# A change to a kernel

A Trainium2 kernel in raw Bass. Each change is traced through the code before it is run; then its result is given, and at the end why.

## The inputs

From the reference program:

~~~python
kernel_name = 'mk_adaln_ffn_d2_seqx_r8_36c87a'
~~~

The reference program's inputs, by name, type and shape:

~~~text
x: float32 [128, 32, 256]
itok_B_0_7: int32 [128]
L0_cond_weights: float32 [8, 32, 32]
L0_ffn_Wg: float32 [256, 4]
L0_ffn_bg: float32 [4]
L0_ffn_W1: float32 [4, 256, 1024]
L0_ffn_W2: float32 [4, 1024, 256]
L1_cond_Wg: float32 [256, 1024]
L1_cond_Wu: float32 [256, 1024]
L1_cond_Wd: float32 [1024, 256]
L1_cond_Ag: float32 [8, 256, 16]
L1_cond_Bg: float32 [8, 16, 1024]
L1_cond_Au: float32 [8, 256, 16]
L1_cond_Bu: float32 [8, 16, 1024]
L1_cond_Ad: float32 [8, 1024, 16]
L1_cond_Bd: float32 [8, 16, 256]
L1_ffn_weight: float32 [256, 256]
L1_ffn_scale_weight: float32 [256]
L1_ffn_bias: float32 [256]
~~~

## The kernel

This version passes the check below. Parts that the changes do not touch are left out, as marked.

~~~python
import concourse.bass as bass
from concourse import mybir
from contextlib import ExitStack
import numpy as np
P = 128
TOK, D, HID = 4096, 256, 1024
G = TOK // P
E, CAP = 4, 1024
Q = CAP // P
KD, KH = D // P, HID // P
BT = 512
GB = BT // P
NB0, NB1 = E * CAP // BT, TOK // BT
NAD = 8
C = 6
SB = BT // 32
# ... lines 17 to 43 left out
def adaln_moe_lora(nc, A, outT):
# ... lines 45 to 48 left out
    x1_rows = nc.dram_tensor("x1_rows", (TOK + P, D), f32).ap()
    b_rows = nc.dram_tensor("b_rows", (2 * P, ROWB), f32).ap()
    ctx = ExitStack()
    with ctx:
# ... lines 53 to 60 left out
        def sem(name):
            return ctx.enter_context(nc.semaphore(name))
        def packed(name, widths, dt):
            t, at, views = sb(name, [P, sum(widths.values())], dt), 0, {}
# ... lines 65 to 71 left out
        ident, iota, before, restart = vf["ident"], vf2["iota"], vf2["before"], vf2["restart"]
# ... lines 73 to 78 left out
        ident_r = sb("ident_r", [P, P], f32r)
        warm = sb("warm", [P, 1], f32)
        adapter_mask, sample_at = before, vi["sample"]
# ... lines 82 to 115 left out
        w1, w2 = two("w1", [P, KD, HID]), two("w2", [P, KH, D])
        w1_raw, w2_raw = sb("w1_raw", [P, KD, HID], f32), sb("w2_raw", [P, KH, D], f32)
# ... lines 118 to 127 left out
        xs = [two(f"xs{i}", [P, KD, BT]) for i in range(2)]
        hid = [two(f"hid{i}", [P, BT]) for i in range(4)]
        hf = [sb(f"hf{i}", [P, BT], f32) for i in range(2)]
# ... lines 131 to 154 left out
        goes_is, sample_id = sb("goes_is", [P, P], bf16), sb("sample_id", [P, P], bf16)
# ... lines 156 to 183 left out
        x1_sb = [sb(f"x1_sb{i}", [P, GB, D], f32) for i in range(2)]
# ... lines 185 to 195 left out
        bank = [ctx.enter_context(nc.psum_tensor(f"bank{i}", [P, BT], f32)) for i in range(8)]
        def y_at(b, q):
            if b == NB0 - 1:
                return bank[4 + q][:, 0:D]
            return bank[2 + 2 * (b % 2) + q // 2][:, (q % 2) * D:(q % 2 + 1) * D]
        pack_in, pack2_in = sem("pack_in"), sem("pack2_in")
        xT_in = [sem(f"xT_in{i}") for i in range(8)]
        x_in = [sem(f"x_in{i}") for i in range(8)]
        fold_w_in, raw0_in, raw1_in = sem("fold_w_in"), sem("raw0_in"), sem("raw1_in")
        flat_out = [sem(f"flat_out{i}") for i in range(4)]
        x1_init, spare_out = sem("x1_init"), sem("spare_out")
        zeroed = sem("zeroed")
        z_mm, z_ev, z_tr, z_in = sem("z_mm"), sem("z_ev"), sem("z_tr"), sem("z_in")
        mix_rows, mixed = sem("mix_rows"), sem("mixed")
        logit_mm, logit_ev, logit_tr = sem("logit_mm"), sem("logit_ev"), sem("logit_tr")
        fold_in, item_mm, item_ev = sem("fold_in"), sem("item_mm"), sem("item_ev")
        ident_in = sem("ident_in")
        hi0, lo0 = sem("hi0"), sem("lo0")
        hi1, lo1 = sem("hi1"), sem("lo1")
        hi1_late, lo1_late = sem("hi1_late"), sem("lo1_late")
        chain = sem("chain")
        asked, counted = sem("asked"), sem("counted")
        ranks_in, ranked = sem("ranks_in"), sem("ranked")
        prob_in, vals_own, vals_in = sem("prob_in"), sem("vals_own"), sem("vals_in")
        route_in, route_mm, route_out = sem("route_in"), sem("route_mm"), sem("route_out")
        gathered, scattered = [sem(f"gathered{i}") for i in range(GB)], sem("scattered")
        up0, gelu0, hi_0, hid0, down0 = sem("up0"), sem("gelu0"), sem("hi_0"), sem("hid0"), sem("down0")
        xsT, xs_hi, xs_lo = sem("xsT"), sem("xs_hi"), sem("xs_lo")
# ... lines 224 to 229 stand in the diff
                                                         sem("phi1"), sem("hid1"), sem("down1"))
        v_mm, v_ev, v_hi, v_lo = sem("v_mm"), sem("v_ev"), sem("v_hi"), sem("v_lo")
        acc1, out_ev = sem("acc1"), sem("out_ev")
        out_done = [sem(f"out_done{i}") for i in range(2)]
        b_out, packed_in, placed, ids_mm, ids_in = (sem("b_out"), sem("packed_in"), sem("placed"), sem("ids_mm"),
                                                    sem("ids_in"))
        b_in = [sem(f"b_in{i}") for i in range(2)]
        a_in = sem("a_in")
        SPLITS = [(raw[n], w) for n, w in (("wg", wg), ("wu", wu), ("ag", ag), ("au", au), ("wd", wd), ("bd", bd))]
        NPLAIN = 4
        LATE_SPLITS = [(raw[n], w) for n, w in (("bg", bg), ("bu", bu), ("ad", ad))]
        def pieces(t):
            n = max(1, 1024 // t.shape[2])
            return [slice(a, min(a + n, t.shape[1])) for a in range(0, t.shape[1], n)]
        NP1 = sum(len(pieces(r)) for r, _ in SPLITS)
# ... lines 245 to 252 stand in the diff
            mine = range(side * SB // 2, (side + 1) * SB // 2)
            to = [queue.value_load(sample_at[0:1, t * SB + i:t * SB + i + 1], min_val=0, max_val=TOK // 32 - 1) for i in mine]
            for k in range(KD):
                queue.wait_ge(out_ev, KD * t + k + 1)
                for i, s_ in zip(mine, to):
                    queue.dma_start(out_v[:, k, bass.ds(s_, 1), :], out_sb[1][:, k, i * 32:(i + 1) * 32].unsqueeze(1)
                                    ).then_inc(out_done[1], 16)
        block = ctx.enter_context(nc.Block())
        @block.sync
        def _(sp):
            xT_v = A["xT"].rearrange("(k p) n -> p k n", p=P)
            x_v = A["x"].rearrange("(g p) d -> p g d", p=P)
            sp.dma_start(pack_i[:, :], A["pack_i"]).then_inc(pack_in, 16)
            sp.dma_start(pack_f[:, :], A["pack_f"]).then_inc(pack_in, 16)
            for i in range(8):
                sp.dma_start(xT[i][:, :, :], xT_v[:, :, i * BT:(i + 1) * BT]).then_inc(xT_in[i], 16)
                if i == 0:
                    sp.dma_start(pack_f2[:, :], A["pack_f2"]).then_inc(pack2_in, 16)
            sp.wait_ge(xT_in[5], 16)
            for i in range(8):
                sp.dma_start(x_sb[:, i * GB:(i + 1) * GB, :], x_v[:, i * GB:(i + 1) * GB, :]).then_inc(x_in[i], 16)
            sp.wait_ge(x_in[5], 16)
            for dst, src in ((wfT, A["wfT"]), (wdT, A["wdT"]), (bdT, A["bdT"])):
                sp.dma_start(dst[:, :, :], src.rearrange("(k p) n -> p k n", p=P)).then_inc(fold_w_in, 16)
            def load_expert(e, done):
                sp.dma_start(w1_raw[:, :, :], A["L0_ffn_W1"][e].rearrange("(k p) n -> p k n", p=P)).then_inc(done, 16)
                sp.dma_start(w2_raw[:, :, :], A["L0_ffn_W2"][e].rearrange("(k p) n -> p k n", p=P)).then_inc(done, 16)
            sp.wait_ge(x_in[7], 16)
            load_expert(0, raw0_in)
            sp.wait_ge(zeroed, 2)
            for rows in (x1_rows, flat_rows):
                sp.dma_start(rows[TOK:TOK + P, :], zeros[:, :]).then_inc(spare_out, 16)
            sp.wait_ge(x_in[7], 16)
            for n, src in (("wg", A["L1_cond_Wg"]), ("wu", A["L1_cond_Wu"]), ("ag", A["ag_all"]), ("au", A["au_all"])):
                sp.dma_start(raw[n][:, :, :], src.rearrange("(k p) n -> p k n", p=P)).then_inc(raw1_in, 16)
            flat_v = flat_rows[0:TOK].rearrange("(g p) d -> p g d", p=P)
            for i in range(8):
                sp.wait_ge(item_ev, (i + 1) * GB)
                sp.dma_start(flat_v[:, i * GB:(i + 1) * GB, :], flat_st[i % 4][:, :, :]).then_inc(flat_out[i % 4], 16)
            for n, src in (("bg", A["bg_all"]), ("bu", A["bu_all"]), ("ad", A["ad_all"])):
                sp.dma_start(raw[n][:, :, :], src.rearrange("(k p) n -> p k n", p=P)).then_inc(raw1_in, 16)
            for e in range(1, E):
                if e == 1:
                    sp.wait_ge(lo0, 4)
                else:
                    sp.wait_ge(w1_new, KH * (e - 1))
                    sp.wait_ge(w2_new, KH * (e - 1))
                load_expert(e, raw0_in)
                if e == 1:
                    sp.wait_ge(gathered[GB - 1], 32)
                    for i in range(4):
                        r = slice(i * TOK // 4, (i + 1) * TOK // 4)
                        sp.dma_start(x1_rows[r, :], A["x"][r, :]).then_inc(x1_init, 16)
                    sp.wait_ge(lo1, NP1)
                    sp.wait_ge(lo1_late, 3)
# ... lines 308 to 313 stand in the diff
                    s_ = sp.value_load(sample_at[0:1, t * SB + i:t * SB + i + 1], min_val=0, max_val=TOK // 32 - 1)
                    sp.dma_start(out_v[:, :, bass.ds(s_, 1), :], out_sb[t % 2][:, :, i * 32:(i + 1) * 32].unsqueeze(2)
                                 ).then_inc(out_done[t % 2], 16)
            last_stores(sp, 0)
            sp.wait_ge(out_done[0], 16 * SB * NB1 // 2)
            sp.wait_ge(out_done[1], 16 * SB * (NB1 // 2 - 1 + KD))
        @block.gpsimd
        def _(pool):
# ... lines 322 to 328 left out
            for r, (hi, lo) in ((w1_raw, w1), (w2_raw, w2)):
                for a in pieces(r):
                    n += 1
                    pool.wait_ge(hi0, n)
                    pool.tensor_tensor(lo[:, a, :], r[:, a, :], hi[:, a, :].bitcast(f32), ALU.subtract).then_inc(lo0, 1)
# ... lines 334 to 339 left out
            pool.tensor_tensor(prob_rest[:, :, :], prob[:, :, :], vals[:, :, :, 3], ALU.subtract).then_inc(vals_own, 1)
# ... lines 341 to 343 left out
            pool.tensor_tensor(vals[:, :, :, 5], prob_rest[:, :, :], vals[:, :, :, 4], ALU.subtract).then_inc(vals_in, 1)
            n = 0
            for r, (hi, lo) in SPLITS:
                for a in pieces(r):
                    n += 1
                    pool.wait_ge(hi1, n)
                    pool.tensor_tensor(lo[:, a, :], r[:, a, :], hi[:, a, :].bitcast(f32), ALU.subtract).then_inc(lo1, 1)
# ... lines 351 to 360 left out
            def scatter(b):
                e, half = b // 2, b % 2
                if b:
                    pool.wait_ge(scattered, 16 * GB * b)
                for q in range(GB):
                    pool.wait_ge(y_out, GB * b + q + 1)
                    pool.indirect_dma_start(
                        out=x1_rows[:, :],
                        out_offset=bass.IndirectOffsetOnAxis(ap=slot_row[:, e, half * GB + q:half * GB + q + 1], axis=0),
                        in_=y_sb[half][:, q, :], in_offset=None, compute_op=ALU.add).then_inc(scattered, 16)
# ... lines 371 to 381 left out
                    scatter(b - 1)
            def gather_b(t):
                if t >= 2:
                    pool.wait_ge(acc1, t - 1)
                pool.indirect_dma_start(
                    out=b_pair[t % 2][:, :].bitcast(f32), out_offset=None, in_=b_rows[:, :],
                    in_offset=bass.IndirectOffsetOnAxis(ap=b_row[:, t:t + 1], axis=0)).then_inc(b_in[t % 2], 16)
# ... lines 389 to 399 stand in the diff
                gather_b(t)
            scatter(NB0 - 1)
            pool.wait_ge(scattered, 16 * GB * NB0)
            pool.wait_ge(ids_in, 5)
            for t in range(2):
                gather_x1(t)
            for t in range(2, NB1):
# ... lines 407 to 409 left out
        def _(act):
            act.wait_ge(pack_in, 32)
            act.activation(ident_r[:, :], ident, ACT.Copy).then_inc(ident_in, 1)
            for h in range(2):
# ... lines 414 to 416 left out
                act.activation(zT[:, :], bank[2 + 5 * h][:, :], ACT.Copy).then_inc(z_ev, 1)
                if h == 0:
                    act.wait_ge(mix_rows, 1)
                    act.wait_ge(zeroed, 2)
                    for s in range(2):
                        r = slice(32 * s, 32 * s + 32)
                        act.activation(mix[r, :, r], mix_row[r, :, :], ACT.Copy).then_inc(mixed, 1)
            for h in range(2):
                act.wait_ge(logit_mm, h + 1)
                act.activation(logitT[:, h, :], bank[5 + h][:, :], ACT.Copy).then_inc(logit_ev, 1)
            for n in range(ITEMS):
                act.wait_ge(item_mm, n + 1)
                src = bank[n % 4]
                if n < G:
                    if n >= 4 * GB and n % GB == 0:
                        act.wait_ge(flat_out[n // GB % 4], 16 * (n // GB // 4))
# ... lines 433 to 439 left out
                if n == ROWS_BEFORE_SPLITS:
                    act.wait_ge(raw0_in, 32)
                    for r, (hi, lo) in ((w1_raw, w1), (w2_raw, w2)):
                        for a in pieces(r):
                            act.activation(hi[:, a, :], r[:, a, :], ACT.Copy).then_inc(hi0, 1)
                if n == G - 1:
# ... lines 446 to 449 left out
                    for r, (hi, lo) in SPLITS[:NPLAIN]:
                        for a in pieces(r):
                            act.activation(hi[:, a, :], r[:, a, :], ACT.Copy).then_inc(hi1, 1)
            act.wait_ge(item_ev, ITEMS)
            for r, (hi, lo) in SPLITS[NPLAIN:]:
                for a in pieces(r):
                    act.activation(hi[:, a, :], r[:, a, :], ACT.Copy).then_inc(hi1, 1)
            act.wait_ge(raw1_in, 112)
            for r, (hi, lo) in LATE_SPLITS:
                act.activation(hi[:, :, :], r[:, :, :], ACT.Copy).then_inc(hi1_late, 1)
            act.activation(warm[:, :], cols[:, 0:1], ACT.Gelu)
# ... lines 461 to 501 stand in the diff
                    at_ = act.value_load(pair_at[0:1, bass.ds(2 * t + i, 1)], min_val=0, max_val=P - RANK)
                    r = slice(i * RANK, (i + 1) * RANK)
                    act.activation(a_pair[par][:, :, 0:3, r],
                                   a_all[0][:, :, bass.ds(at_, RANK)].bitcast(f32).unsqueeze(2).to_broadcast(
                                       [P, 2 * KD + KH, 3, RANK]), ACT.Copy)
                    last = act.activation(a_pair[par][:, :, 3, r], a_all[1][:, :, bass.ds(at_, RANK)].bitcast(f32), ACT.Copy)
                last.then_inc(a_in, 1)
# ... lines 509 to 515 stand in the diff
                act.activation(x1T[par][:, k, :], bank[7][:, :], ACT.Copy)
                act.activation(x1s[par][0][:, k, :], bank[7][:, :], ACT.Copy).then_inc(x1_act, 1)
            def steps1(t, par, first, last):
                for h in range(KH):
                    s = KH * t + h
                    act.wait_ge(gate1, s + 1)
                    if not (first and h < 2):
                        act.wait_ge(prod1, s - 1)
# ... lines 524 to 530 left out
            for k in range(KD):
                act.wait_ge(x1_t, k + 1)
                act.activation(x1s[0][0][:, k, :], bank[4 + k][:, :], ACT.Copy).then_inc(x1_act, 1)
# ... lines 534 to 545 left out
        def _(dve):
# ... lines 547 to 655 left out
            def route_make(e, part, parts=4):
                g = slice(part * G // parts, (part + 1) * G // parts)
                n = G // parts
                link(dve.tensor_tensor(onehot_q[:, g, :], over(pos_q[:, e, g], Q),
                                       iota_b[:, 0:Q].unsqueeze(1).to_broadcast([P, n, Q]), ALU.is_equal))
                dve.tensor_tensor(slotted[:, g, :, :], over(onehot_q[:, g, :], C),
                                  vals[:, e, g, :].unsqueeze(2).to_broadcast([P, n, Q, C]), ALU.mult)
                dve.tensor_tensor(onehot_r[:, g, :], over(pos_r[:, e, g], P),
                                  iota_b[:, :].unsqueeze(1).to_broadcast([P, n, P]), ALU.is_equal).then_inc(route_in, 1)
            def route_read(e):
                dve.wait_ge(route_mm, e + 1)
                link(dve.tensor_copy(routed[:, :, :], bank[7][:, 0:Q * C].rearrange("p (q c) -> p q c", c=C)))
                link(dve.scalar_tensor_tensor(route_t[:, 0, :], routed[:, :, 1], float(P), routed[:, :, 0], ALU.mult, ALU.add))
                link(dve.tensor_scalar(route_t[:, 1, :], routed[:, :, 2], -1.0, 1.0, ALU.mult, ALU.add))
                link(dve.scalar_tensor_tensor(slot_row[:, e, :], route_t[:, 1, :], cols[:, 1:2], route_t[:, 0, :], ALU.mult, ALU.add))
                link(dve.tensor_tensor(route_t[:, 2, :], routed[:, :, 3], routed[:, :, 4], ALU.add))
                dve.tensor_tensor(slot_p[:, e, :], route_t[:, 2, :], routed[:, :, 5], ALU.add).then_inc(route_out, 1)
# ... lines 673 to 675 left out
            def slots_lo(b, k, src):
                dve.wait_ge(xs_hi, KD * b + k + 1)
                hi, lo = xs[b % 2]
                dve.tensor_tensor(lo[:, k, :], src[:, :], hi[:, k, :].bitcast(f32), ALU.subtract).then_inc(xs_lo, 1)
            n_new = 0
            def new_lo(lo, hi, r, done):
                nonlocal n_new
                n_new += 1
                dve.wait_ge(nw_hi, n_new)
                dve.tensor_tensor(lo, r, hi.bitcast(f32), ALU.subtract).then_inc(done, 1)
            def count_adapters():
                link(dve.tensor_copy(sample_f[:, :], vi["sample"]))
                link(dve.tensor_tensor(adapters[:, :, :], sample_f[:, :].unsqueeze(1).to_broadcast([P, NAD, P]),
                                       over(vf2_iota8, P), ALU.is_equal))
                link(dve.tensor_reduce(left[:, 0, :], adapters[:, :, :], AX.X, ALU.add))
                link(dve.tensor_scalar(left[:, 0, :], left[:, 0, :], float(NAD), None, ALU.mult))
            def rank_samples():
                link(dve.tensor_tensor(adapters[:, 0, :], sample_f[:, :], ident, ALU.mult))
                link(dve.tensor_reduce(own_id[:, :], adapters[:, 0, :], AX.X, ALU.add))
                dve.tensor_scalar(adapter_is[:, :], vf2_iota8, own_id[:, :], None, ALU.is_equal)
                link(dve.scalar_tensor_tensor(adapters[:, 0, :], sample_f[:, :], own_id[:, :], before, ALU.is_equal, ALU.mult))
                link(dve.tensor_reduce(sample_rank[:, :], adapters[:, 0, :], AX.X, ALU.add))
                dve.tensor_copy(order[:, 0, :], vf2_iota8)
                dve.tensor_scalar(order[:, 1, :], vf2_iota8, -1.0, None, ALU.mult)
                link(dve.tensor_scalar(sample_rank[:, :], sample_rank[:, :], float(NAD), None, ALU.mult))
            def choose_pair(t):
                link(dve.tensor_tensor(keys[:, 0, :], order[:, 0, :], left[:, t, :], ALU.add))
                link(dve.tensor_tensor(keys[:, 1, :], order[:, 1, :], left[:, t, :], ALU.subtract))
                link(dve.tensor_reduce(ends[:, :], keys[:, :, :], AX.X, ALU.max))
                link(dve.tensor_tensor(pair_is[:, t, :, :], keys[:, :, :], over(ends[:, :], NAD), ALU.is_equal))
                link(dve.scalar_tensor_tensor(order[:, :, :], pair_is[:, t, 1, :].unsqueeze(1).to_broadcast([P, 2, NAD]),
                                              -DEAD, order[:, :, :], ALU.mult, ALU.add))
            def fill_tile(t):
                link(dve.tensor_tensor(taken[:, :], pair_is[:, t, 1, :], left[:, t, :], ALU.mult))
                link(dve.tensor_reduce(small8[:, :], taken[:, :], AX.X, ALU.add))
                link(dve.tensor_scalar(fill8[:, t:t + 1], small8[:, :], -1.0, float(NAD * SB), ALU.mult, ALU.add))
                link(dve.tensor_tensor(rest[:, :], left[:, t, :], taken[:, :], ALU.subtract))
                link(dve.tensor_scalar(taken[:, :], pair_is[:, t, 0, :], fill8[:, t:t + 1], None, ALU.mult))
                link(dve.tensor_tensor(left[:, t + 1, :], rest[:, :], taken[:, :], ALU.subtract))
            def sample_places():
                own_t = lambda n: adapter_is[:, :].unsqueeze(1).to_broadcast([P, n, NAD])
                link(dve.tensor_tensor(place[:, :, :], left[:, :, :], own_t(NB1 + 1), ALU.mult))
                link(dve.tensor_reduce(left_at[:, :], place[:, :, :], AX.X, ALU.add))
                link(dve.tensor_tensor(place[:, 0:NB1, :], pair_is[:, :, 1, :], own_t(NB1), ALU.mult))
                link(dve.tensor_reduce(off_at[:, :], place[:, 0:NB1, :], AX.X, ALU.add))
                link(dve.tensor_tensor(off_at[:, :], off_at[:, :], fill8[:, :], ALU.mult))
                link(dve.scalar_tensor_tensor(off_at[:, :], iota[:, 0:NB1], float(NAD * SB), off_at[:, :], ALU.mult, ALU.add))
                link(dve.tensor_tensor(off_at[:, :], off_at[:, :], left_at[:, 1:NB1 + 1], ALU.subtract))
            def sample_goes():
                link(dve.tensor_scalar(below[:, :], left_at[:, :], sample_rank[:, :], None, ALU.is_gt))
                link(dve.tensor_tensor(below[:, 0:NB1], below[:, 0:NB1], below[:, 1:NB1 + 1], ALU.subtract))
                link(dve.tensor_tensor(off_at[:, :], off_at[:, :], below[:, 0:NB1], ALU.mult))
                link(dve.tensor_reduce(goes_to[:, :], off_at[:, :], AX.X, ALU.add))
                link(dve.tensor_scalar(goes_to[:, :], goes_to[:, :], sample_rank[:, :], 1.0 / NAD, ALU.add, ALU.mult))
                link(dve.tensor_copy(sample_id[:, :], cols[:, 0:1].to_broadcast([P, P])))
                dve.tensor_scalar(goes_is[:, :], iota, goes_to[:, :], None, ALU.is_equal).then_inc(placed, 1)
            def pair_rows():
                link(dve.tensor_tensor(pair_prod[:, :, :], pair_is[:, :, :, :].rearrange("p t i a -> p (t i) a"),
                                       vf2_iota8.unsqueeze(1).to_broadcast([P, NB1 * 2, NAD]), ALU.mult))
                link(dve.tensor_reduce(pair_id[:, :, :].rearrange("p t i -> p (t i)"), pair_prod[:, :, :], AX.X, ALU.add))
                link(dve.tensor_scalar(pair_at[:, :], pair_id[:, :, :].rearrange("p t i -> p (t i)"), float(RANK), None, ALU.mult))
                link(dve.tensor_tensor(b_row_f[:, 0, :], pair_id[:, :, 1], pair_id[:, :, 0], ALU.subtract))
                link(dve.scalar_tensor_tensor(b_row_f[:, 1, :], b_row_f[:, 0, :], cols[:, 3:4], pair_id[:, :, 0], ALU.mult, ALU.add))
                link(dve.tensor_scalar(b_row[:, :], b_row_f[:, 1, :], float(RANK), cols[:, 5:6], ALU.mult, ALU.add))
                mask_t = adapter_mask[:, :].rearrange("p (t i) -> p t i", t=NB1)
                link(dve.scalar_tensor_tensor(mask_t, iota[:, 0:SB].unsqueeze(1).to_broadcast([P, NB1, SB]), float(NAD),
                                              over(fill8[:, :], SB), ALU.mult, ALU.is_lt))
                dve.tensor_scalar(adapter_mask[:, :], adapter_mask[:, :], cols[:, 4:5], cols[:, 3:4], ALU.mult, ALU.add
                                  ).then_inc(packed_in, 1)
            def sample_rows():
                dve.wait_ge(ids_mm, 1)
                dve.tensor_copy(sample_at[:, :], bank[2][:, 0:P]).then_inc(ids_in, 1)
                for b4 in range(4):
                    r = slice(32 * b4, 32 * b4 + 32)
                    dve.tensor_scalar(x1_row[r, :], bank[2][r, 0:P].rearrange("p (j b) -> p j b", b=4)[:, :, b4], 32.0,
# ... lines 751 to 799 stand in the diff
                                         src[:, :].rearrange("p (s n) -> p s n", n=32), over(m, 32), ALU.mult)
            def x1_low(par, n, k, src):
                dve.wait_ge(x1_act, n)
                dve.tensor_tensor(x1s[par][1][:, k, :], src, x1s[par][0][:, k, :].bitcast(f32),
                                  ALU.subtract).then_inc(x1_lo, 1)
            def u_parts(t, j, parts, src):
                n = 2 * t + j + 1
                dve.wait_ge(u_mm, n)
                masked(um[j], src, t).then_inc(u_ev, 1)
                dve.wait_ge(u_ev, n)
# ... lines 810 to 821 left out
            def finish_out(t, par, wait_store, halves=False):
                if wait_store is not None:
# ... lines 824 to 829 left out
            def steps1(t, par, pair, first, last):
                for h in range(KH):
                    s = KH * t + h
                    if h == 2 and not first:
                        before_ = pair if par else pair - 1
                        prior = None if isinstance(pair, int) and before_ <= 0 else 16 * SB * before_
# ... lines 836 to 846 left out
                    dve.tensor_tensor(hid1[h % 4][1][:, :], prod[h % 2][:, :], hid1[h % 4][0][:, :].bitcast(f32),
                                      ALU.subtract).then_inc(hid1_s, 1)
# ... lines 849 to 870 left out
        def _(pe):
            def product(out, lhs, rhs, start, stop):
                (lh, ll), (rh, rl) = lhs, rhs
                pe.matmul(out, lh, rh, start=start, stop=False, skip_group_check=True)
                pe.matmul(out, lh, rl, start=False, stop=False, skip_group_check=True)
                return pe.matmul(out, ll, rh, start=False, stop=stop, skip_group_check=True)
            def at(parts, *index):
                return tuple(p[index] for p in parts)
            every = slice(None)
# ... lines 880 to 918 left out
            def item(n):
# ... lines 920 to 924 left out
                if n < G:
                    if n % GB == 0:
                        pe.wait_ge(x_in[n // GB], 16)
# ... lines 928 to 959 left out
            def route(e):
                if e:
                    pe.wait_ge(route_out, e)
                for g in range(G):
                    if g % (G // 4) == 0:
                        pe.wait_ge(route_in, 4 * e + g // (G // 4) + 1)
                    last = pe.matmul(bank[7][:, 0:Q * C], onehot_r[:, g, :], slotted[:, g, :, :].rearrange("p q c -> p (q c)"),
                                     start=g == 0, stop=g == G - 1)
                last.then_inc(route_mm, 1)
            def slots_transposed(b, k, into):
                if b:
                    pe.wait_ge(xs_lo, KD * b + k)
                for c in range(GB):
                    if b == 0 and k == 0 and c:
                        keep_busy(WAIT_ROWS, bank[2], w1)
                    pe.wait_ge(gathered[c], 16 * (b + 1))
                    last = pe.transpose(into[:, c * P:(c + 1) * P].bitcast(f32r), xg[:, c, k * P:(k + 1) * P].bitcast(f32r), ident_r[:, :])
                last.then_inc(xsT, 1)
            route(0)
            pe.wait_ge(ident_in, 1)
            pe.wait_ge(lo0, 4)
            pe.wait_ge(item_ev, ITEMS)
            keep_busy(WAIT_GATHER, bank[2], w1)
# ... lines 983 to 1039 stand in the diff
            def with_pair(out, par, i, rhs, start, stop):
                hi, lo = rhs
                pe.matmul(out[:, :], a_pair[par][:, i, :, :].rearrange("p a r -> p (a r)"), hi, start=start, stop=False,
                          skip_group_check=True)
                return pe.matmul(out[0:96, :], a_pair[par][:, i, 0:3, :].rearrange("p a r -> p (a r)"), lo, start=False, stop=stop,
                                 skip_group_check=True)
            def low_rank(par, i, into):
                for k in range(KD):
                    last = with_pair(into, par, i * KD + k, at(x1s[par], every, k, every), k == 0, k == KD - 1)
# ... lines 1049 to 1057 stand in the diff
                    low_rank(par, 0, bank[7])
                if h == 6:
                    pe.wait_ge(u_ev, 2 * t + 1)
                    low_rank(par, 1, bank[7])
            def base_half(w, par, out, h):
                hc = slice(h * P, (h + 1) * P)
                for k in range(KD):
                    product(out[:, :], at(w, every, k, hc), at(x1s[par], every, k, every), start=k == 0, stop=False)
            def pair_half(par, pair, i, u, out, h, done, u_parts_done):
                if h == 0:
                    pe.wait_ge(u_lo, u_parts_done)
                    pe.wait_ge(b_in[par], 16 * (pair + 1))
# ... lines 1070 to 1089 left out
            def steps1(t, par, pair, first, last):
                for h in range(KH):
# ... lines 1092 to 1100 left out
                    if not (first and h < 2):
                        base_half(wu, par, bank[2 + h % 2], h)
                    pair_half(par, pair, 1, uu[par], bank[2 + h % 2], h, up1, 2 * t + 2)
                    if h >= 2:
                        down1_(s - 2, h - 2, t, par, first)
                    elif not first:
                        down1_(s - 2, KH - 2 + h, t - 1, 1 - par, False)
                    if not last:
                        prepare(t + 1, 1 - par, pair + par, h)
# ... lines 1110 to 1117 stand in the diff
                for i, (w_hi, w_lo) in enumerate((wg, wu)):
                    pe.matmul(bank[2 * i][:, :], w_hi[:, k, hc], x1s[0][0][:, k, :], start=k == 0, stop=False, skip_group_check=True)
                    pe.matmul(bank[2 * i][:, :], w_lo[:, k, hc], x1s[0][0][:, k, :], start=False, stop=False, skip_group_check=True)
            pe.wait_ge(x1_lo, KD)
            pe.wait_ge(a_in, 1)
            low_rank(0, 0, bank[7])
            low_rank(0, 1, bank[6])
            for i, (w_hi, _) in enumerate((wg, wu)):
                for k in range(KD):
                    pe.matmul(bank[2 * i][:, :], w_hi[:, k, hc], x1s[0][1][:, k, :], start=False, stop=False, skip_group_check=True)
# ... lines 1128 to 1182 left out
~~~

## The check

Each version is built for the chip and then run in the instruction-level simulator with its race detector on. The run must end, and the outputs must be finite and agree with the reference within bounds. A version can fail by a data race, a semaphore race, a deadlock, NaN or inf, wrong values, a read of memory that it has not written, or a refusal by the build. The simulator fills memory that was never written with NaN and refuses most reads of bytes that still belong to an earlier tile.

## Change 1, to the kernel above

~~~diff
--- before.py
+++ after.py
@@ -224,6 +224,7 @@
         y_out = sem("y_out")
         nw_hi, w1_new, w2_new = sem("nw_hi"), sem("w1_new"), sem("w2_new")
         x1_in = [sem(f"x1_in{i}") for i in range(2)]
+        first_in = [sem(f"first_in{q}") for q in range(GB)]
         x1_t, x1_act, x1_lo = sem("x1_t"), sem("x1_act"), sem("x1_lo")
         u_mm, u_ev, u_hi, u_lo = sem("u_mm"), sem("u_ev"), sem("u_hi"), sem("u_lo")
         gate1, up1, silu1, prod1, phi1, hid1_s, down1 = (sem("gate1"), sem("up1"), sem("silu1"), sem("prod1"),
@@ -245,8 +246,14 @@
         ITEMS = G + KH // 2 + 1
         ROWS_BEFORE_SPLITS = 22
         ROWS_FIRST = 12
+        LAST0 = KH * (NB0 - 1)
+        STEPS0 = LAST0 + 2 * KH
+        def step0(s):
+            part = max(0, (s - LAST0) // KH)
+            n = BT // 2 if s >= LAST0 else BT
+            return min(s // KH, NB0 - 1), s % KH, part, slice(part * n, (part + 1) * n), slice(0, n)
         PLAN_STEPS = [*range(4 * KH + 2, 5 * KH + 2), *range(6 * KH, 7 * KH)]
-        WAIT_GATHER, WAIT_ROWS, WAIT_PARTS0, WAIT_X1 = 8, 2, 6, 32
+        WAIT_GATHER, WAIT_ROWS, WAIT_PARTS0, WAIT_X1 = 8, 2, 6, 40
         out_v = outT.rearrange("k p (s n) -> p k s n", n=32)
         def last_stores(queue, side):
             t = NB1 - 1
@@ -308,6 +315,12 @@
                     for i, part in enumerate(b_all):
                         sp.dma_start(b_rows[i * P:(i + 1) * P, :], part[:, 0, :].bitcast(f32)).then_inc(b_out, 16)
             sp.wait_ge(ids_in, 1)
+            x1_v = x1_rows[0:TOK].rearrange("(s n) d -> n s d", n=32)
+            first = [sp.value_load(sample_at[0:1, i:i + 1], min_val=0, max_val=TOK // 32 - 1) for i in range(SB // 2)]
+            sp.wait_ge(scattered, 16 * GB * NB0)
+            for i, s_ in enumerate(first):
+                r = slice(i % GB * 32, i % GB * 32 + 32)
+                sp.dma_start(x1_sb[0][r, i // GB, :].unsqueeze(1), x1_v[:, bass.ds(s_, 1), :]).then_inc(first_in[i // GB], 16)
             for t in range(NB1 - 1):
                 sp.wait_ge(out_ev, KD * (t + 1))
                 for i in range(SB):
@@ -389,11 +402,11 @@
             def gather_x1(t):
                 if t >= 2:
                     pool.wait_ge(x1_t, KD * (t - 1))
-                for q in range(GB):
+                for q in range(GB // 2 if t == 0 else 0, GB):
                     pool.indirect_dma_start(
                         out=x1_sb[t % 2][:, q, :], out_offset=None, in_=x1_rows[:, :],
                         in_offset=bass.IndirectOffsetOnAxis(ap=x1_row[:, t * GB + q:t * GB + q + 1], axis=0),
-                    ).then_inc(x1_in[t % 2], 16)
+                    ).then_inc(first_in[q] if t == 0 else x1_in[t % 2], 16)
             pool.wait_ge(b_out, 32)
             pool.wait_ge(packed_in, 1)
             for t in range(2):
@@ -461,41 +474,42 @@
             def slots_hi(b, k, src):
                 act.wait_ge(xsT, KD * b + k + 1)
                 act.activation(xs[b % 2][0][:, k, :], src[:, :], ACT.Copy).then_inc(xs_hi, 1)
-            def rows_of_y(b):
+            def rows_of_y(b, quarters):
                 e = b // 2
-                if b >= 2:
+                if b >= 2 and quarters[0] == 0:
                     act.wait_ge(scattered, 16 * GB * (b - 1))
-                for q in range(GB):
-                    if b == NB0 - 1:
-                        act.wait_ge(down0, KH * NB0 - GB + q + 1)
+                for q in quarters:
+                    if b == NB0 - 1 and q >= 2:
+                        act.wait_ge(down0, STEPS0 - GB + q + 1)
                     elif q == 0:
                         act.wait_ge(down0, KH * (b + 1))
                     act.activation(y_sb[b % 2][:, q, :], y_at(b, q), ACT.Copy,
                                    scale=slot_p[:, e, (b % 2) * GB + q:(b % 2) * GB + q + 1]).then_inc(y_out, 1)
             for k in range(KD):
                 slots_hi(0, k, bank[6 + k])
-            for b in range(NB0):
-                for h in range(KH):
-                    s = KH * b + h
-                    act.wait_ge(up0, s + 1)
-                    if s >= 2:
-                        act.wait_ge(hid0, s - 1)
-                    act.activation(hf[s % 2][:, :], bank[s % 2][:, :], ACT.Gelu).then_inc(gelu0, 1)
-                    if h == 1 and b:
-                        rows_of_y(b - 1)
-                    if h in (4, 6) and b + 1 < NB0:
-                        slots_hi(b + 1, (4, 6).index(h), bank[6])
-                    if b % 2 and b < NB0 - 1:
-                        if h == 0:
-                            act.wait_ge(raw0_in, 32 * (b // 2 + 2))
-                        hc = slice(h * P, (h + 1) * P)
-                        act.activation(w1[0][:, :, hc], w1_raw[:, :, hc], ACT.Copy).then_inc(nw_hi, 1)
-                        if h >= 2:
-                            act.wait_ge(down0, s - 1)
-                            act.activation(w2[0][:, h - 2, :], w2_raw[:, h - 2, :], ACT.Copy).then_inc(nw_hi, 1)
-                    if b and b % 2 == 0 and h < 2:
+            for s in range(STEPS0):
+                b, h, part, _, n = step0(s)
+                act.wait_ge(up0, s + 1)
+                if s >= 2:
+                    act.wait_ge(hid0, s - 1)
+                act.activation(hf[s % 2][:, n], bank[s % 2][:, n], ACT.Gelu).then_inc(gelu0, 1)
+                if h == 1 and part:
+                    rows_of_y(b, (0, 1))
+                elif h == 1 and b:
+                    rows_of_y(b - 1, range(GB))
+                if h in (4, 6) and b + 1 < NB0:
+                    slots_hi(b + 1, (4, 6).index(h), bank[6])
+                if b % 2 and b < NB0 - 1:
+                    if h == 0:
+                        act.wait_ge(raw0_in, 32 * (b // 2 + 2))
+                    hc = slice(h * P, (h + 1) * P)
+                    act.activation(w1[0][:, :, hc], w1_raw[:, :, hc], ACT.Copy).then_inc(nw_hi, 1)
+                    if h >= 2:
                         act.wait_ge(down0, s - 1)
-                        act.activation(w2[0][:, KH - 2 + h, :], w2_raw[:, KH - 2 + h, :], ACT.Copy).then_inc(nw_hi, 1)
+                        act.activation(w2[0][:, h - 2, :], w2_raw[:, h - 2, :], ACT.Copy).then_inc(nw_hi, 1)
+                if b and b % 2 == 0 and h < 2:
+                    act.wait_ge(down0, s - 1)
+                    act.activation(w2[0][:, KH - 2 + h, :], w2_raw[:, KH - 2 + h, :], ACT.Copy).then_inc(nw_hi, 1)
             def adapter_columns(t, par, done):
                 act.wait_ge(*done)
                 for i in range(2):
@@ -509,7 +523,7 @@
             act.wait_ge(lo1, NP1)
             act.wait_ge(lo1_late, 3)
             adapter_columns(0, 0, (packed_in, 1))
-            rows_of_y(NB0 - 1)
+            rows_of_y(NB0 - 1, (2, 3))
             act.activation(warm[:, :], cols[:, 0:1], ACT.Silu)
             def x1_parts(par, n, k):
                 act.wait_ge(x1_t, n)
@@ -751,49 +765,48 @@
                                       cols[r, 2:3], ALU.mult, ALU.add).then_inc(ids_in, 1)
             for k in range(KD):
                 slots_lo(0, k, bank[6 + k])
-            for b in range(NB0):
-                for h in range(KH):
-                    s = KH * b + h
-                    hi, lo = hid[s % 4]
-                    dve.wait_ge(gelu0, s + 1)
-                    if s >= 4:
-                        dve.wait_ge(down0, s - 3)
-                    dve.tensor_copy(hi[:, :], hf[s % 2][:, :]).then_inc(hi_0, 1)
-                    dve.wait_ge(hi_0, s + 1)
-                    dve.tensor_tensor(lo[:, :], hf[s % 2][:, :], hi[:, :].bitcast(f32), ALU.subtract).then_inc(hid0, 1)
-                    if h in (4, 6) and b + 1 < NB0:
-                        slots_lo(b + 1, (4, 6).index(h), bank[6])
-                    if b < E - 1 and 1 <= h < 5:
-                        if h == 1 and b:
-                            dve.wait_ge(route_mm, b + 1)
-                        route_make(b + 1, h - 1)
-                    if b < E - 1 and h == 7:
-                        route_read(b + 1)
-                    if b == 0 and h in (0, 5, 6):
-                        j = (0, 5, 6).index(h)
-                        dve.wait_ge(hi1_late, j + 1)
-                        r, (hi_, lo_) = LATE_SPLITS[j]
-                        dve.tensor_tensor(lo_[:, :, :], r[:, :, :], hi_[:, :, :].bitcast(f32), ALU.subtract).then_inc(lo1_late, 1)
-                    if b % 2 and b < NB0 - 1:
-                        hc = slice(h * P, (h + 1) * P)
-                        new_lo(w1[1][:, :, hc], w1[0][:, :, hc], w1_raw[:, :, hc], w1_new)
-                        if h >= 2:
-                            new_lo(w2[1][:, h - 2, :], w2[0][:, h - 2, :], w2_raw[:, h - 2, :], w2_new)
-                    if b and b % 2 == 0 and h < 2:
-                        new_lo(w2[1][:, KH - 2 + h, :], w2[0][:, KH - 2 + h, :], w2_raw[:, KH - 2 + h, :], w2_new)
-                    if b == 4 and h < 2:
-                        count_adapters() if h == 0 else rank_samples()
-                    if s in PLAN_STEPS:
-                        n = PLAN_STEPS.index(s)
-                        choose_pair(n // 2) if n % 2 == 0 else fill_tile(n // 2)
-                    if b == NB0 - 1 and h == 0:
-                        pair_rows()
-                    if b == NB0 - 1 and h == 1:
-                        sample_places()
-                    if b == NB0 - 1 and h == 2:
-                        sample_goes()
-                    if b == NB0 - 1 and h == 5:
-                        sample_rows()
+            for s in range(STEPS0):
+                b, h, part, _, n = step0(s)
+                hi, lo = hid[s % 4]
+                dve.wait_ge(gelu0, s + 1)
+                if s >= 4:
+                    dve.wait_ge(down0, s - 3)
+                dve.tensor_copy(hi[:, n], hf[s % 2][:, n]).then_inc(hi_0, 1)
+                dve.wait_ge(hi_0, s + 1)
+                dve.tensor_tensor(lo[:, n], hf[s % 2][:, n], hi[:, n].bitcast(f32), ALU.subtract).then_inc(hid0, 1)
+                if h in (4, 6) and b + 1 < NB0:
+                    slots_lo(b + 1, (4, 6).index(h), bank[6])
+                if b < E - 1 and 1 <= h < 5:
+                    if h == 1 and b:
+                        dve.wait_ge(route_mm, b + 1)
+                    route_make(b + 1, h - 1)
+                if b < E - 1 and h == 7:
+                    route_read(b + 1)
+                if b == 0 and h in (0, 5, 6):
+                    j = (0, 5, 6).index(h)
+                    dve.wait_ge(hi1_late, j + 1)
+                    r, (hi_, lo_) = LATE_SPLITS[j]
+                    dve.tensor_tensor(lo_[:, :, :], r[:, :, :], hi_[:, :, :].bitcast(f32), ALU.subtract).then_inc(lo1_late, 1)
+                if b % 2 and b < NB0 - 1:
+                    hc = slice(h * P, (h + 1) * P)
+                    new_lo(w1[1][:, :, hc], w1[0][:, :, hc], w1_raw[:, :, hc], w1_new)
+                    if h >= 2:
+                        new_lo(w2[1][:, h - 2, :], w2[0][:, h - 2, :], w2_raw[:, h - 2, :], w2_new)
+                if b and b % 2 == 0 and h < 2:
+                    new_lo(w2[1][:, KH - 2 + h, :], w2[0][:, KH - 2 + h, :], w2_raw[:, KH - 2 + h, :], w2_new)
+                if b == 4 and h < 2:
+                    count_adapters() if h == 0 else rank_samples()
+                if s in PLAN_STEPS:
+                    i = PLAN_STEPS.index(s)
+                    choose_pair(i // 2) if i % 2 == 0 else fill_tile(i // 2)
+                if s == LAST0:
+                    pair_rows()
+                if s == LAST0 + 2:
+                    sample_places()
+                if s == LAST0 + 4:
+                    sample_goes()
+                if s == LAST0 + KH:
+                    sample_rows()
             def masked(dst, src, t):
                 m = adapter_mask[:, bass.ds(t * SB, SB)]
                 return dve.tensor_tensor(dst[:, :].rearrange("p (s n) -> p s n", n=32),
@@ -983,57 +996,48 @@
             for k in range(KD):
                 slots_transposed(0, k, bank[6 + k])
             keep_busy(WAIT_PARTS0, bank[2], w1)
-            def down(s):
-                b, h = s // KH, s % KH
+            def down(s, split=False):
+                b, h, part, _, n = step0(s)
                 pe.wait_ge(hid0, s + 1)
-                if h == 0 and b >= 2:
+                if h == 0 and b >= 2 and not part:
                     pe.wait_ge(y_out, GB * (b - 1))
                 if b % 2 == 0 and b:
                     pe.wait_ge(w2_new, KH * (b // 2 - 1) + h + 1)
-                for q in range(GB):
-                    out = y_at(b, q)
-                    last = product(out, at(hid[s % 4], every, slice(q * P, (q + 1) * P)), at(w2, every, h, every),
+                for i in range(n.stop // P):
+                    q = 2 * part + i
+                    last = product(y_at(b, q), at(hid[s % 4], every, slice(i * P, (i + 1) * P)), at(w2, every, h, every),
                                    start=h == 0 and (q % 2 == 0 or b == NB0 - 1), stop=h == KH - 1)
-                last.then_inc(down0, 1)
-            for b in range(NB0):
-                for h in range(KH):
-                    s = KH * b + h
-                    if s >= 2:
-                        pe.wait_ge(gelu0, s - 1)
-                    if h == 0:
-                        pe.wait_ge(xs_lo, KD * (b + 1))
-                    if b % 2 == 0 and b:
-                        pe.wait_ge(w1_new, KH * (b // 2 - 1) + h + 1)
-                    for k in range(KD):
-                        last = product(bank[s % 2][:, :], at(w1, every, k, slice(h * P, (h + 1) * P)),
-                                       at(xs[b % 2], every, k, every), start=k == 0, stop=k == KD - 1)
-                    last.then_inc(up0, 1)
-                    if 2 <= s < KH * NB0 - 2:
-                        down(s - 2)
-                    if h in (3, 5) and b + 1 < NB0:
-                        slots_transposed(b + 1, (3, 5).index(h), bank[6])
-                    if h == 6 and b < E - 1:
-                        route(b + 1)
-                    if h == 4 and b == NB0 - 1:
-                        pe.wait_ge(placed, 1)
-                        pe.wait_ge(y_out, GB * (NB0 - 1))
-                        pe.matmul(bank[2][:, 0:P], sample_id[:, :], goes_is[:, :], start=True, stop=True).then_inc(ids_mm, 1)
-            def down_quarter(s, q):
-                pe.wait_ge(hid0, s + 1)
-                return product(y_at(NB0 - 1, q), at(hid[s % 4], every, slice(q * P, (q + 1) * P)), at(w2, every, s % KH, every),
-                               start=False, stop=s == KH * NB0 - 1)
-            end = KH * NB0
-            for q in range(2):
-                for s in range(end - 4, end - 1):
-                    down_quarter(s, q)
-            for q in range(GB):
-                for s in range(end - 4 if q >= 2 else end - 1, end):
-                    last = down_quarter(s, q)
-                last.then_inc(down0, 1)
+                    if split:
+                        last.then_inc(down0, 1)
+                if not split:
+                    last.then_inc(down0, 1)
+            for s in range(STEPS0):
+                b, h, part, c, n = step0(s)
+                if s >= 2:
+                    pe.wait_ge(gelu0, s - 1)
+                if h == 0 and not part:
+                    pe.wait_ge(xs_lo, KD * (b + 1))
+                if b % 2 == 0 and b:
+                    pe.wait_ge(w1_new, KH * (b // 2 - 1) + h + 1)
+                for k in range(KD):
+                    last = product(bank[s % 2][:, n], at(w1, every, k, slice(h * P, (h + 1) * P)),
+                                   at(xs[b % 2], every, k, c), start=k == 0, stop=k == KD - 1)
+                last.then_inc(up0, 1)
+                if s >= 2:
+                    down(s - 2)
+                if h in (3, 5) and b + 1 < NB0:
+                    slots_transposed(b + 1, (3, 5).index(h), bank[6])
+                if h == 6 and b < E - 1:
+                    route(b + 1)
+                if s == LAST0 + KH - 1:
+                    pe.wait_ge(placed, 1)
+                    pe.wait_ge(y_out, GB * (NB0 - 1))
+                    pe.matmul(bank[2][:, 0:P], sample_id[:, :], goes_is[:, :], start=True, stop=True).then_inc(ids_mm, 1)
+            down(STEPS0 - 2)
+            down(STEPS0 - 1, split=True)
             def x1_transposed(par, loads, prior, k, into):
                 pe.wait_ge(x1_in[par], loads)
-                if prior is not None:
-                    pe.wait_ge(*prior)
+                pe.wait_ge(*prior)
                 for c in range(GB):
                     last = pe.transpose(into[:, c * P:(c + 1) * P].bitcast(f32r), x1_sb[par][:, c, k * P:(k + 1) * P].bitcast(f32r), ident_r[:, :])
                 last.then_inc(x1_t, 1)
@@ -1049,9 +1053,9 @@
                 last.then_inc(u_mm, 1)
             def prepare(t, par, pair, h):
                 if h == 3:
-                    x1_transposed(par, 16 * GB * (pair + 1), (u_ev, 2 * t), 0, bank[7])
+                    x1_transposed(par, 16 * GB * (pair + par), (u_ev, 2 * t), 0, bank[7])
                 if h == 4:
-                    x1_transposed(par, 16 * GB * (pair + 1), (x1_act, KD * t + 1), 1, bank[7])
+                    x1_transposed(par, 16 * GB * (pair + par), (x1_act, KD * t + 1), 1, bank[7])
                 if h == 5:
                     pe.wait_ge(x1_lo, KD * (t + 1))
                     pe.wait_ge(a_in, t + 1)
@@ -1110,8 +1114,13 @@
             pe.wait_ge(lo1, NP1)
             pe.wait_ge(lo1_late, 3)
             keep_busy(WAIT_X1, bank[0], wg)
-            for k in range(KD):
-                x1_transposed(0, 16 * GB, None, k, bank[4 + k])
+            for c in range(GB):
+                pe.wait_ge(first_in[c], 16 * GB if c < GB // 2 else 16)
+                for k in range(KD):
+                    last = pe.transpose(bank[4 + k][:, c * P:(c + 1) * P].bitcast(f32r),
+                                        x1_sb[0][:, c, k * P:(k + 1) * P].bitcast(f32r), ident_r[:, :])
+                    if c == GB - 1:
+                        last.then_inc(x1_t, 1)
             hc = slice(0, P)
             for k in range(KD):
                 pe.wait_ge(x1_act, k + 1)
~~~

### Trace

1. The diff, hunk by hunk.
 - Semaphores: adds `first_in[0..3]`.
 - Constants: `LAST0` = 56, `STEPS0` = 72, `step0`, and `WAIT_X1` 32 to 40.
 - SP: eight direct loads into `x1_sb[0]` chunks 0 and 1, on `first_in[0..1]`.
 - Pool: `gather_x1(0)` covers only q = 2, 3, on `first_in[2..3]`.
 - ACT: the loop runs over `s` in 0..71; `rows_of_y` takes quarters; the call after the loop does (2, 3).
 - DVE: the same flat loop, with the planning calls moved.
 - PE: flat loop, `down(s, split)`, `down_quarter` removed; banks 0 to 7; semaphore `down0`.
 - PE phase 1: `prepare` counts become `pair + par`, and the first transposes are chunked by `first_in[c]` into banks 4 and 5.

2. `step0` by hand. s=0 gives (b 0, h 0, part 0, 0:512, 0:512). s=55 gives b 6, h 7. s=56 gives b 7, h 0, part 0, columns 0:256. s=63 is h 7 of part 0. s=64 gives b=min(8,7)=7, h 0, part 1, columns 256:512, local 0:256. s=71 is h 7 of part 1. The last block becomes two 256-column halves, each with eight hidden steps. Shapes agree: the up product writes `bank[s % 2][:, n]` of 256 columns from `xs[1][:, k, c]` of 256.

3. SP loads. Is `sample_at` ready? `sp.wait_ge(ids_in, 1)` follows the DVE copy that carries the first `ids_in` increment. `scattered` at 16*4*8 = 512 is the full total. For i=0..7, rows `i % 4 * 32` and chunk `i // 4` give four DMAs per semaphore, 64 in all. PE waits `16 * GB` = 64 for c = 0, 1 and 16 for c = 2, 3, where pool issues one gather each. Each wait is for the full count, which the Trainium skill's DMA page requires before the data counts as landed. Both sides of a load are [32, 1, 256]. This closes.

4. `x1_in` counts. Tile 0 no longer increments `x1_in[0]`. Tile 1 has par 1, pair 0: wait 64*(0+1) = 64, met by its four gathers. Tile 2 has par 0, pair 1: 64, now the first four on `x1_in[0]`. Tile 3: 64*2 = 128. These agree.

5. Planning order. `pair_rows` runs at s=56, `sample_places` at 58, `sample_goes` at 60, `sample_rows` at 64. PE waits `placed` at s=63, after `down(61)`. DVE step 60 needs gelu0 61 and down0 57, which PE has long enabled. The `y_out` wait is 28, supplied when ACT runs `rows_of_y(6)` at s=57 after down0 reaches 56, which is `down(55)`, issued by PE at s=57. `sample_rows` at s=64 waits `ids_mm`, issued at PE step 63. No cycle appears.

6. Banks of the last block. `y_at(7, q)` is bank 4+q. `down(56)` waits y_out 24, so block 5 has left banks 4 and 5. Bank 6 last held transposed slots for block 7; PE waited `xs_lo` 16 at s=56. Part 1 first writes bank 6 at `down(64)`, with `start` true because h==0 and b is 7. At s=65 ACT runs `rows_of_y(7, (0, 1))`, waits scattered 384 and, at q=0, down0 64. PE issues `down(63)` within its step 65, so 64 is exactly the end of part 0. Banks 4 and 5 are safe.

7. Does `down0` also match for q = 2 and 3? Producers, in issue order:
 - In the loop, `if s >= 2: down(s - 2)` with s=2..71 gives `down(0)`..`down(69)`: 70 increments.
 - `down(STEPS0 - 2)` is `down(70)`: count 71.
 - `down(STEPS0 - 1, split=True)`: `n.stop // P` = 2 trips, each with `last.then_inc(down0, 1)`. The i=0 product, q=2 in bank 6, makes 72; the i=1 product, q=3 in bank 7, makes 73.

 The consumer waits `act.wait_ge(down0, STEPS0 - GB + q + 1)`. For q=2 this is 72-4+2+1 = 71; for q=3 it is 72. The value 71 means only that `down(70)` is complete. Bank 6 still has its last three matmuls, those of h=7 in `down(71)`, to come. The value 72 means only that q=2 is complete, so bank 7 still has its last three.

8. Was the old constant consistent? Old loop: `down(0)`..`down(59)`, 60 increments, then four quarter increments 61..64. The old wait 64-4+q+1 gave 61..64, exact. The new sequence has 71 increments before the split pair, so the formula falls one short.

9. Could another wait order ACT behind `down(71)`? After its step 71, ACT runs `act.wait_ge(lo1, NP1)`, `act.wait_ge(lo1_late, 3)`, then `adapter_columns(0, 0, (packed_in, 1))`, then `rows_of_y(7, (2, 3))`. The first two come from splits made earlier, `packed_in` from `pair_rows` at s=56. In step 71 ACT waits hid0 70 and up0 72. PE's `up0` 72 is issued before `down(69)`, `down(70)` and `down(71)`. The `scattered` wait sits under `quarters[0] == 0`, skipped for (2, 3). Nothing covers the last products.

10. What do the two accesses do? PE writes bank 6 columns 0:256 across all partitions while ACT reads the same columns. The Trainium skill's PSUM page says a TensorE write and a ScalarE read in one bank and quadrant at once raise a collision error, and that such accesses need semaphore guarding. Even if ACT happens to be late because of the adapter copies, its wait does not require the final product, so no happens-before edge exists. The q=3 read of bank 7 has the same gap.

11. Remaining places. DVE's `down0` wait `s - 3` counts whole steps; at s=71 it needs 68, unaffected by the split. The first phase-1 transposes write banks 4 and 5; `first_in` follows scattered 512, hence y_out 32 and ACT's reads. Bank 2's ids are read before ids_in 5, which precedes the pool gathers behind `first_in[2]`. `keep_busy` on bank 0 follows the hid0 72 wait, which implies that Gelu has read the bank. These close.

12. Weighing. The loads, counts and planning moves hold. The `down0` threshold for the last two quarters is one too low on every schedule, leaving ACT's reads of banks 6 and 7 unordered with PE's final writes. Stale partial sums would be the consequence if the run went on, but the race detector should report the unordered PSUM accesses first. The forecast is a data race.

Verdict before the run: it fails with a data race (chance of passing: 4 in 100).

### Result

The version failed with a data race.

~~~text
PsumBankConflict: PSUM bank conflict (core 0): Activation READ(bank6) and the earlier PE WRITE(bank6) both use PSUM bank 6, partitions 0-31, and nothing orders them: the earlier instruction is PE instruction #1541 and engine Activation is only synchronized with PE instructions through #1538.
Prior Instruction I-7437 :  PE Matmult out=[dt.float32@bank6_set:[[512, 128], [1, 256]]] in=[dt.float32r@w2_hi_94_set+1792:[[2048, 128], [1, 256]], dt.float32r@hid3_lo_118_set:[[512, 128], [1, 128]]] start_tensor_calc=False stop_tensor_calc=True tile_size=(128, 128) tile_position=(0, 0)  update:S[down0]++1
Current Instruction I-3097 : ACT Activation wait:S[down0]>=71 out=[dt.float32@y_sb1_122_set+512:[[1024, 128], [1, 256]]] in=[dt.float32@bank6_set:[[512, 128], [1, 256]], 0, dt.float32@slot_p_67_set+30:[[32, 128], [1, 1]], 0] func=ActivationFunctionType.Copy  update:S[y_out]++1
~~~

## Trying a fix

Step 7 found it: `down0>=71` for bank 6 stops at PE #1538, the last product of `down(70)`, while #1541, with the increment to 72, is still unordered. Raising both waits, to 72 and 73, repairs it; only this consumer formula is one short.

~~~diff
--- before.py
+++ after.py
@@ -481,5 +481,5 @@
                 for q in quarters:
                     if b == NB0 - 1 and q >= 2:
-                        act.wait_ge(down0, STEPS0 - GB + q + 1)
+                        act.wait_ge(down0, STEPS0 - GB + q + 2)
                     elif q == 0:
                         act.wait_ge(down0, KH * (b + 1))
~~~

For q = 2 the wait becomes 72 and for q = 3 it becomes 73, the exact counts at which banks 6 and 7 are finished. The total of `down0` is 73, so neither wait is unreachable, and PE needs nothing from these reads before its last products. The remaining risk is a fault that the early stop hid, in the direct loads, `first_in` or left-out phase 1 code; the printed counts there agree, so a pass is likely. Chance of passing: 88 in 100.

The patched version passed the check.

The passing run confirms that waits of 72 and 73 order both late quarters behind their last products; it was not run on a chip. The patch cures the fault and adds no more order than needed, since each threshold is the increment that the quarter's own final product carries. It gives up no part of the change: the eight direct loads, the halved last block and the split increments stay. No other printed `down0` wait needs mending.

## Why change 1 failed

The rule that decides the case is that a wait for a count, by itself, orders a reader behind a write only if the count cannot be reached without an increment carried by that write or by an instruction that completes after it. In the split step that increment is `last.then_inc(down0, 1)` on the last product of each late quarter. Before the change, the formula met exactly such increments, one for each of the four quarters.

A chip would be exposed too. The Trainium skill's PSUM page says a TensorE write and a ScalarE access in one bank and quadrant at once raise `PSUM_COLLISION` and spoil the read; without overlap, an early read takes a partial sum. How often the timing would overlap was not run.

The trace in hindsight. Step 7 decided it, and step 8's recount of the old sequence also holds: its exact match is what protected the old kernel.

The result confirms the bank 6 half of steps 9 and 10: no other edge carried Activation far enough. The bank 7 read is the same shortfall by arithmetic; the message does not name it, and the patched version waits 73 for it. That version's pass leaves no checker objection to the loads, `x1_in` counts and planning moves of steps 3 to 6. The producers of `lo1` and `lo1_late` that step 9 relies on are printed: Pool's loop over `SPLITS`, and DVE's `LATE_SPLITS` lines in block 0.

To carry over. When a change alters where or how often a semaphore is incremented, list the producer's increments to the very last one and recompute each consumer's threshold, so that it takes in an increment that comes no earlier than the last write of the data it reads.
